# A change to a kernel

A Trainium2 kernel in raw Bass. Each change is traced through the code before it is run; then its result is given, and at the end why.

## The inputs

The reference program's inputs, by name, type and shape:

~~~text
L0_attn_x: float32 [16, 512, 128]
L0_attn_W_in: float32 [128, 512]
L0_attn_W_xp: float32 [256, 129]
L0_attn_W_B: float32 [64, 256]
L0_attn_W_C: float32 [64, 256]
L0_attn_W_out: float32 [256, 128]
L0_attn_D: float32 [256]
L0_attn_A_log: float32 []
L0_ffn_Wg: float32 [8, 128]
L0_ffn_ln_scale: float32 [8, 128]
L0_ffn_ln_bias: float32 [8, 128]
L0_ffn_W1: float32 [8, 128, 32]
L0_ffn_b1: float32 [8, 32]
L0_ffn_W2: float32 [8, 32, 128]
L0_ffn_b2: float32 [8, 128]
L1_attn_Wq: float32 [1024, 128]
L1_attn_Wk: float32 [1024, 128]
L1_attn_Wv: float32 [128, 128]
L1_attn_Wdl: float32 [192, 128]
L1_attn_Wdt: float32 [16, 128]
L1_attn_Wout: float32 [128, 128]
L1_attn_A_log: float32 [16]
L1_attn_dt_bias: float32 [16]
L1_attn_Lp: float32 [16, 12]
L1_attn_ln_g: float32 [128]
L1_attn_ln_b: float32 [128]
L1_ffn_wf: float32 [128, 128]
L1_ffn_uf: float32 [128, 128]
L1_ffn_bf: float32 [128]
L1_ffn_wi: float32 [128, 128]
L1_ffn_ui: float32 [128, 128]
L1_ffn_bi: float32 [128]
L1_ffn_wc: float32 [128, 128]
L1_ffn_uc: float32 [128, 128]
L1_ffn_bc: float32 [128]
L1_ffn_wo: float32 [128, 128]
L1_ffn_uo: float32 [128, 128]
L1_ffn_bo: float32 [128]
L1_ffn_in_c: float32 [128]
~~~

## The kernel

This version passes the check below. Parts that the changes do not touch are left out, as marked.

~~~python
import numpy as np
B, T, D = 16, 512, 128
TILES = T // 128
INNER, STATE = 256, 64
E, HID = 8, 32
H, HS, HD = 16, 64, 8
LEVELS = 10
CHUNK = 32
NODES = 32
EPS = 1e-5
BIG = 1e30
def _weight_columns():
# ... lines 13 to 27 left out
    at, out = 0, {}
# ... lines 29 to 32 left out
def build(nc, x, weights, consts, out):
# ... lines 34 to 37 left out
    ACT, ALU, AX = mybir.ActivationFunctionType, mybir.AluOpType, mybir.AxisListType
    wat, wwidth = _offsets(_weight_columns())
    cat, cwidth = _offsets(_const_columns())
    with ExitStack() as ctx:
        def sb(name, cols, dt=fp32, rows=128):
# ... lines 43 to 47 left out
        kept = wat["WinT"][0]
        W = sb("W", kept)
        K = sb("K", cwidth)
        def w(name, a=0, b=None, rows=128):
            at, width = wat[name]
            t = W if at < kept else gx
            at -= 0 if at < kept else kept
            return t[0:rows, at + a:at + (width if b is None else b)]
        def k(name, a=0, b=None, rows=128):
            at, width = cat[name]
            return K[0:rows, at + a:at + (width if b is None else b)]
        def tile(t, n, width=128):
            return t[:, n * width:(n + 1) * width]
        ident = k("ident")
        MB = sb("MB", INNER)
        MC = sb("MC", INNER)
        Mdelta = sb("Mdelta", 128)
        Gh = sb("Gh", H * 128, fp32r)
        Gl = sb("Gl", H * 128, fp32r)
        GT = sb("GT", H * 128)
        gates_xh = sb("gates_xh", 3 * D, fp32r)
        gates_xl = sb("gates_xl", 3 * D, fp32r)
        bias_u = sb("bias_u", 2)
        neg_a0 = sb("neg_a0", 1)
        neg_a1 = sb("neg_a1", H)
        expert_b = sb("expert_b", E * HID, bf16, 32)
        b2_b = sb("b2_b", D, bf16, 32)
        ones = sb("ones", 1)
# ... lines 76 to 86 left out
        xi = sb("xi", 2 * T)
        y = sb("y", 2 * T)
        th = sb("th", 2 * T)
        gelu = sb("gelu", 2 * T)
        lgT = sb("lgT", T, fp32, 32)
        oh = sb("oh", T, fp32, 32)
        ohT = lgT
        lv = sb("lv", 4 * 128 + 64)
        am = lv[0:32, :]
# ... lines 96 to 99 left out
        mv1 = sb("mv1", TILES * 2)
        sm1 = sb("sm1", 2 * TILES)
# ... lines 102 to 117 left out
        gx = sb("gx", H * T)
        pair = sb("pair", TILES * 512)
# ... lines 120 to 123 left out
        rbit = sb("rbit", 5)
# ... lines 125 to 127 left out
        vbd = sb("vbd", TILES * 512)
# ... lines 129 to 140 left out
        WQ, WK = w("Wq"), w("Wk")
# ... lines 142 to 144 left out
        end_hx = free[0:7] + [tile(GT, n, T) for n in range(4)] + [tile(gx, n, T) for n in range(5)]
        end_res = free[7:14] + [tile(vp, n, T) for n in range(4)] + [tile(gx, n, T) for n in range(5, 9)] + [res[:, :]]
# ... lines 147 to 154 stand in the diff
            c0_ps c1_ps ch0_ready ch1_ready yd0_ready yd1_ready z0_ps z1_ps th0_ready th1_ready
            sz0_ready sz1_ready y0_ready y1_ready u0_ps u1_ps g0_ready g1_ready out0_ps x1_ready
            st1_ready mv1_ready ln1_ready r1_ready xn1_ready x1T_ps x1T_ready x1Th_ready x1Tl_ready vdw_ps vdw_ready hx_stored
# ... lines 158 to 164 left out
        R = {n: sem(n) for n in names}
        def later(i, n=0):
            return not (isinstance(i, int) and i == 0 and n == 0)
        def view(ap, spec, **sizes):
            return ap.rearrange(spec, **sizes)
        def spread(ap, shape):
            return ap.broadcast_to(shape)
# ... lines 172 to 180 stand in the diff
            stages(B - 1, None)
# ... lines 182 to 194 stand in the diff
                src = x[j:j + 1] if isinstance(j, int) else x[bass.ds(j, 1)]
                sp.dma_start(view(xin[:, :], "p (a k d) -> p a k d", a=1, d=D),
# ... lines 197 to 199 left out
            def store_hx(i):
                sp.wait_ge(R["vdw_ready"], 4 * i + 4)
                sp.dma_start(view(row(hx_dram, i), "p (k d) -> p k d", d=D),
                             view(vdw[:, :], "p (k c) -> p k c", k=TILES)[:, :, 304:432]).then_inc(R["hx_stored"], 16)
            def store_res(i):
                sp.wait_ge(R["res_ready"], i + 1)
                sp.dma_start(row(res_dram, i), res[:, :]).then_inc(R["res_stored"], 16)
            def load(group):
                for b in range(*GROUPS[group]):
                    sp.dma_start(end_hx[b], row(hx_dram, b)).then_inc(R[f"end_loaded{group}"], 16)
# ... lines 210 to 216 stand in the diff
                    sp.wait_ge(R["hx_stored"], 16 * (B - 1))
# ... lines 218 to 227 stand in the diff
                        sp.wait_ge(R["end_add"], b + 1)
                        sp.dma_start(view(out[b], "(k p) d -> p k d", p=128),
                                     view(end_hx[b], "p (k d) -> p k d", d=D)).then_inc(R["end_stored"], 16)
                sp.wait_ge(R["res_stored"], 16 * (B - 1))
                sp.wait_ge(R["hx_stored"], 16 * B)
                sp.wait_ge(R["m_ps"], 4 * B)
                sp.wait_ge(R["r_ps"], 4 * B)
                load(1)
                sp.wait_ge(R["s_ps"], 4 * B)
                load(2)
                store(0)
# ... lines 239 to 284 stand in the diff
                    pe.wait_ge(R["g0_ready"], 1)
                pe.wait_ge(R["xn_ready"], j + 1)
# ... lines 287 to 292 stand in the diff
                    pe.wait_ge(R["g1_ready"], 1)
                pe.wait_ge(R["xh_ready"], j + 1)
                for n in range(TILES):
                    mm = pe.transpose(tile(P0[1], n), tile(xh, n), ident)
                mm.then_inc(R["xhT_ps"], 1)
            def logits(j):
                if not isinstance(j, int):
                    pe.wait_ge(R["tg_ready"], j - 1)
                elif j == 1:
# ... lines 302 to 307 stand in the diff
                pe.matmul(P0[bank][:, :], lhs, xnT[:, :], start=True, stop=True).then_inc(R[done], 1)
            def scan_x(j):
                project(j, 1, "xhT_ready", j + 1, w("Win", 0, 128), "xi0_ps")
                project(j, 2, "top1_steps", 7 * j + 1, w("Win", 128, 256), "xi1_ps")
            def scan_b(j):
                project(j, 0, "delta_ready", j + 1, MB[:, 0:128], "b0_ps")
                project(j, 1, "xi0_ready", j + 1, MB[:, 128:256], "b1_ps")
            def scan_c(j, q):
                if q == 0:
                    project(j, 2, "xi1_ready", j + 1, MC[:, 0:128], "c0_ps")
                else:
                    project(j, 0, "bx0_ready", j + 1, MC[:, 128:256], "c1_ps")
            def gate_z(j, q):
                if q == 0:
                    project(j, 1, "bx1_ready", j + 1, w("Win", 256, 384), "z0_ps")
                else:
                    project(j, 2, "ch0_ready", j + 1, w("Win", 384, 512), "z1_ps")
            def gate_u(j, q):
# ... lines 326 to 346 left out
            def turn_x1(j):
# ... lines 348 to 352 left out
                for n in range(TILES):
                    mm = pe.transpose(tile(P1[0], n), tile(xn1, n), ident)
                mm.then_inc(R["x1T_ps"], 1)
            def values(j):
# ... lines 357 to 364 left out
                    pe.matmul(P1[(2 + n) % 5][:, 0:VDW], tile(x1T, n), w("Wvdw"), start=True, stop=True)\
                        .then_inc(R["vdw_ps"], 1)
            def heads(i, a, b):
                for h in range(a, b):
                    if h < 4:
                        pe.wait_ge(R["vdw_ready"], 4 * i + h + 1)
                    else:
# ... lines 372 to 379 stand in the diff
            def running_sums(i):
# ... lines 381 to 383 left out
                for n in range(1, TILES):
                    mm = pe.matmul(P1[2][:, H * n:64], spread(ones[:, 0:1], [128, 128]), g[:, 0:64 - H * n],
                                   start=False, stop=(n == TILES - 1))
                mm.then_inc(R["cgT_ps"], 1)
# ... lines 388 to 481 left out
            def project_out(i):
                pe.wait_ge(R["ytT_ready"], i + 1)
                for n in range(TILES):
                    mm = pe.matmul(tile(P1[1], n), tile(ytT, n), w("WoutT"), start=True, stop=True)
                mm.then_inc(R["wo_ps"], 1)
            def recurrence(i, j, n):
# ... lines 488 to 492 left out
                pe.wait_ge(R[free], B if j is None else j + 1)
# ... lines 494 to 498 left out
            def stages(i, j):
                if j is None:
                    for n in range(3):
                        recurrence(i, j, n)
# ... lines 503 to 509 stand in the diff
                    running_sums(i)
# ... lines 511 to 521 stand in the diff
                    cell_out()
                if i is not None:
                    heads(i, 12, 14)
                if j is not None:
# ... lines 526 to 533 stand in the diff
                    pair_scores(i, 0)
# ... lines 535 to 587 left out
            def cell_out():
                pe.wait_ge(R["c_ready"], B)
                pe.wait_ge(R["tf_ready"], B)
# ... lines 591 to 632 stand in the diff
                    .then_inc(R["ln0_steps"], 1)
                act.wait_ge(R["ln0_steps"], 2 * j + 1)
                act.activation(sm0[:, 4:8], sm0[:, 0:4], ACT.Exp, scale=-0.5).then_inc(R["r0_ready"], 1)
                act.wait_ge(R["vr_steps"], 2 * j + 2)
# ... lines 637 to 647 stand in the diff
                act.activation(xhT[:, :], P0[1][:, :], ACT.Copy).then_inc(R["xhT_ready"], 1)
            def delta(j):
# ... lines 650 to 652 left out
                act.activation(sp0[:, :], P0[0][:, :], ACT.Abs).then_inc(R["sp0_steps"], 1)
                act.wait_ge(R["sp0_steps"], 3 * j + 1)
                act.activation(sp0[:, :], sp0[:, :], ACT.Exp, scale=-1.0).then_inc(R["sp0_steps"], 1)
                act.wait_ge(R["sp0_steps"], 3 * j + 2)
                act.activation(sp0[:, :], sp0[:, :], ACT.Ln, bias=1.0).then_inc(R["sp0_steps"], 1)
            def decay(j):
                act.wait_ge(R["delta_ready"], j + 1)
                act.activation(decay0[:, :], decay0[:, :], ACT.Exp, scale=neg_a0[:, 0:1]).then_inc(R["decay0_ready"], 1)
            def xi_copy(j):
                if later(j):
                    act.wait_ge(R["yd1_ready"], j)
# ... lines 664 to 681 stand in the diff
                    .then_inc(R[ln], 1)
                act.wait_ge(R[ln], i + 1)
                act.activation(sm[:, 4:8], sm[:, 0:4], ACT.Exp, scale=-0.5).then_inc(R[done], 1)
            def rstd2(i):
                rstd(i, mv2[:, :], sm2, "mv2_ready", "ln2_ready", "r2_ready")
            def turned1(i):
                if later(i):
                    act.wait_ge(R["lev_ps"], 4 * i)
                act.wait_ge(R["x1T_ps"], i + 1)
                act.activation(x1T[:, :], P1[0][:, :], ACT.Copy).then_inc(R["x1T_ready"], 1)
            def high_part(i):
                if later(i):
                    act.wait_ge(R["g_ps"], i)
                act.wait_ge(R["x1T_ps"], i + 1)
                act.activation(x1Th[:, :], P1[0][:, :], ACT.Copy).then_inc(R["x1Th_ready"], 1)
            def values(i):
# ... lines 698 to 778 left out
            def recurrence(i, n):
                ps, done = (("f_ps", "tf_ready"), ("i_ps", "ti_ready"), ("g_ps", "tg_ready"))[n]
                act.wait_ge(R[ps], i + 1)
                act.activation((tf, ti, tg)[n][:, :], P0[n][:, :], ACT.Tanh, bias=w("gate_b", n, n + 1),
                               scale=(0.5, 0.5, 1.0)[n]).then_inc(R[done], 1)
            def end_tanh(b):
                act.wait_ge(R["end_sum"], b + 1)
                act.activation(end_hx[b], end_hx[b], ACT.Tanh).then_inc(R["end_tanh"], 1)
            def stages(i, j):
# ... lines 788 to 791 left out
                if i is not None:
                    if j is None:
                        gate_logs(i)
                    heads(i, 0, 2)
                    if j is not None:
# ... lines 797 to 803 stand in the diff
                if j is None:
                    gelus()
# ... lines 806 to 810 left out
                if j is not None:
                    delta(j)
                if i is not None:
# ... lines 814 to 821 stand in the diff
                    heads(i, 12, 14)
                    if later(i):
# ... lines 824 to 831 stand in the diff
                    left_halves(i, 0, 2)
# ... lines 833 to 835 left out
# ... lines 836 to 842 stand in the diff
                        end_tanh(b)
                if j is not None:
                    rstd(j, mv1[:, :], sm1, "mv1_ready", "ln1_ready", "r1_ready")
# ... lines 846 to 856 left out
            def after():
                for b in range(*GROUPS[2]):
# ... lines 859 to 918 stand in the diff
                                           rbit[:, level - 1:level], ALU.mult))
                step(dve.scalar_tensor_tensor(own_coef[:, 0:5], ones_to[:, 1:6], -2.0, ones_to[:, 0:5], ALU.mult, ALU.add))
                step(dve.tensor_copy(own_coef[:, 5:6], ones_to[:, 5:6]))
# ... lines 922 to 938 stand in the diff
                last.then_inc(R[mv_ready], 1)
            def normalise(dst, src, mv, r):
                for n in range(TILES):
                    last = dve.tensor_scalar(tile(dst, n), tile(src, n), mv[:, 2 * n:2 * n + 1], r[:, n:n + 1],
                                             ALU.subtract, ALU.mult)
                return last
            def norm0(j):
# ... lines 946 to 955 left out
            def second_norm0(j):
                dve.wait_ge(R["q0_ready"], j + 1)
                dve.tensor_tensor(sm0[:, 24:28], sm0[:, 20:24], sm0[:, 4:8], ALU.mult).then_inc(R["rr_ready"], 1)
                if later(j):
                    dve.wait_ge(R["xhT_ps"], j)
                dve.wait_ge(R["rr_ready"], j + 1)
                normalise(xh, xin, mv0, sm0[:, 24:28]).then_inc(R["xh_ready"], 1)
            def turn_logits(j):
                dve.wait_ge(R["logit_ps"], j + 1)
                dve.transpose(lgT[:, :], P0[2][0:32, :]).then_inc(R["top1_steps"], 1)
# ... lines 966 to 992 left out
            def delta(j):
                dve.wait_ge(R["sp0_steps"], 3 * j + 3)
                if later(j):
                    dve.wait_ge(R["h1_ready"], j)
                dve.scalar_tensor_tensor(decay0[:, :], P0[0][:, :], 0.0, sp0[:, :], ALU.max, ALU.add)\
                    .then_inc(R["delta_ready"], 1)
            def scan_inputs(j):
                if later(j):
                    dve.wait_ge(R["out0_ps"], j)
                for q, bank in ((0, 0), (1, 1)):
                    dve.wait_ge(R[f"b{q}_ps"], j + 1)
                    dve.wait_ge(R[f"xi{q}_ready"], j + 1)
                    dve.tensor_tensor(tile(y, q, T), P0[bank][:, :], tile(xi, q, T), ALU.mult)\
                        .then_inc(R[f"bx{q}_ready"], 1)
# ... lines 1007 to 1028 left out
            def sum0(j):
                dve.wait_ge(R["out0_ps"], j + 1)
                if later(j):
                    dve.wait_ge(R["res_init"], j)
                dve.tensor_tensor(x1[:, :], P0[2][:, :], xin[:, :], ALU.add).then_inc(R["x1_ready"], 1)
            def norm1(i):
                dve.wait_ge(R["x1_ready"], i + 1)
                stats(x1, st1, mv1, "st1_ready", "mv1_ready", i)
                dve.wait_ge(R["r1_ready"], i + 1)
                if later(i):
                    dve.wait_ge(R["skip_ready"], i)
                    dve.wait_ge(R["r_ps"], 4 * i)
                normalise(xn1, x1, mv1, sm1[:, 4:8]).then_inc(R["xn1_ready"], 1)
            def low_part(i):
                dve.wait_ge(R["x1Th_ready"], i + 1)
                dve.tensor_tensor(x1Tl[:, :], x1T[:, :], x1Th[:, :], ALU.subtract).then_inc(R["x1Tl_ready"], 1)
# ... lines 1045 to 1201 left out
            def recurrence(i):
# ... lines 1203 to 1211 left out
                dve.scalar_tensor_tensor(cell[:, :], tf[:, :], 0.5, ti[:, :], ALU.mult, ALU.add).then_inc(R["c_ready"], 1)
            def cell_out():
                dve.wait_ge(R["cp_ps"], 1)
                dve.tensor_tensor(view(c_out[:, :], "p (k d) -> p k d", d=D), view(P0[0][:, :], "p (k d) -> p k d", d=D),
                                  spread(w("bo").unsqueeze(1), [128, TILES, D]), ALU.add).then_inc(R["cp_ready"], 1)
            def end_add(b):
                dve.wait_ge(R["end_tanh"], b + 1)
                if b == B - 1:
# ... lines 1220 to 1230 stand in the diff
                    if later(i):
# ... lines 1232 to 1276 left out
                if i is not None:
                    own_heads(i, 2)
                    level_sum(i, 2)
# ... lines 1280 to 1288 stand in the diff
                if i is not None:
# ... lines 1290 to 1295 left out
            def after():
                for b in range(GROUPS[2][0]):
                    end_add(b)
                attention_out(B - 1)
                stats2(B - 1)
                for b in range(GROUPS[2][0], B - 1):
# ... lines 1302 to 1308 stand in the diff
                pool.wait_ge(R["x1_ready"], j + 1)
                if later(j):
                    pool.wait_ge(R["res_stored"], 16 * j)
# ... lines 1312 to 1318 stand in the diff
                    pool.tensor_tensor(pw, pw, spread(cgt[:, H * n:H * n + H].unsqueeze(2), [128, H, CHUNK]), ALU.subtract)\
                        .then_inc(R["diff_ready"], 1)
            def level_values(i):
# ... lines 1322 to 1324 left out
                at = 0
                for n, runs in enumerate((((0, 5),), ((0, 3), (4, 1)), ((0, 4),), ((0, 3),))):
                    v = view(vdw[:, VDW * n:VDW * n + 128], "p (h e) -> p h e", e=HD)
                    bt = view(beta[:, 80 * n:80 * n + 80], "p (s h) -> p s h", h=H)
                    for slot, count in runs:
                        last = pool.tensor_tensor(view(vp[:, at:at + 128 * count], "p (s h e) -> p s h e", s=count, e=HD),
                                                  spread(v.unsqueeze(1), [128, count, H, HD]),
                                                  spread(bt[:, slot:slot + count].unsqueeze(3), [128, count, H, HD]),
                                                  ALU.mult)
# ... lines 1334 to 1340 stand in the diff
            def finish(i):
                pool.wait_ge(R["n_ready"], i + 1)
                pool.tensor_tensor(view(skip[:, :], "p (k d) -> p k d", d=D), view(skip[:, :], "p (k d) -> p k d", d=D),
                                   spread(w("lng").unsqueeze(1), [128, TILES, D]), ALU.mult).then_inc(R["ng_ready"], 1)
                pool.wait_ge(R["ng_ready"], i + 1)
                pool.tensor_tensor(res[:, :], res[:, :], skip[:, :], ALU.add).then_inc(R["res_ready"], 1)
# ... lines 1347 to 1354 stand in the diff
                    finish(i - 1)
                residual(i)
                keep_skip(i)
                if j is None:
                    pool.wait_ge(R["cp_ready"], 1)
                    for group, (a, b) in enumerate(GROUPS):
# ... lines 1361 to 1367 stand in the diff
def _pack(columns, parts):
    at, width = _offsets(columns)
# ... lines 1370 to 1373 left out
def _consts():
# ... lines 1375 to 1379 left out
    right = np.zeros((128, NODES), np.float32)
    at = 0
    for level in range(5, 0, -1):
        size = 1 << level
        for m in range(CHUNK // size):
            inside = (q // size == m)
            first = q % size < size // 2
# ... lines 1387 to 1401 left out
    expert = np.zeros((8, E * HID), np.float32)
# ... lines 1403 to 1423 left out
    rows = lambda v, n=128: _np.repeat(v.reshape(1, -1), n, 0)
    heads = lambda v: _np.concatenate([_columns_of(v[:H * HS // 2], HS), _columns_of(v[H * HS // 2:], HS)], 0)
# ... lines 1426 to 1458 left out
~~~

## The check

Each version is built for the chip and then run in the instruction-level simulator with its race detector on. The run must end, and the outputs must be finite and agree with the reference within bounds. A version can fail by a data race, a semaphore race, a deadlock, NaN or inf, wrong values, a read of memory that it has not written, or a refusal by the build. The simulator fills memory that was never written with NaN and refuses most reads of bytes that still belong to an earlier tile.

## Change 1, to the kernel above

~~~diff
--- before.py
+++ after.py
@@ -147,8 +147,7 @@
         c_out = sp0
         P0 = [psum(f"p0_{n}") for n in range(3)]
         P1 = [psum(f"p1_{n}") for n in range(5)]
-        names = """loaded heads_loaded folded basis setup_ps setup_ev setup_done G_ps G_ready Gh_ready Gl_ready
-            gates_xh_ready gates_xl_ready
+        names = """ident_loaded front_loaded products_loaded consts_loaded heads_loaded loaded folded setup_ps setup_ev bias_ready G_ps G_ready Gh_ready Gl_ready gates_xh_ready gates_xl_ready
             x_loaded st0_ready mv0_ready ln0_steps r0_ready vr_steps q0_ready rr_ready xn_ready xh_ready
             xnT_ps xhT_ps xnT_ready xhT_ready logit_ps top1_steps ohT_ready delta_ps sp0_steps delta_ready decay0_ready
             xi0_ps xi1_ps xi0_ready xi1_ready b0_ps b1_ps bx0_ready bx1_ready h0_ready h1_ready
@@ -172,9 +171,8 @@
         def head_bank(h):
             return P1[(2 + h) % 5] if h < 4 else P1[(3, 4, 0)[(h - 4) % 3]]
         block = ctx.enter_context(nc.Block())
-        def schedule(eng, stages, before, after):
-            before()
-            stages(None, 0)
+        def schedule(eng, first, stages, after):
+            first()
             stages(0, 1)
             with eng.Fori(1, B - 1) as i:
                 stages(i, i + 1)
@@ -182,13 +180,15 @@
             after()
         @block.sync
         def _(sp):
-            def before():
+            def first():
                 load_x(0)
-                first = wat["Wq"][0]
-                sp.dma_start(gx[:, 0:first - kept], weights[:, kept:first]).then_inc(R["loaded"], 16)
-                sp.dma_start(K[:, :], consts).then_inc(R["loaded"], 16)
-                sp.dma_start(W[:, :], weights[:, 0:kept]).then_inc(R["loaded"], 16)
-                sp.dma_start(gx[:, first - kept:wwidth - kept], weights[:, first:wwidth]).then_inc(R["heads_loaded"], 16)
+                heads, rest, front = wat["Wq"][0], cat["sel6"][0], wat["Wvdw"][0]
+                sp.dma_start(K[:, 0:rest], consts[:, 0:rest]).then_inc(R["ident_loaded"], 16)
+                sp.dma_start(W[:, 0:front], weights[:, 0:front]).then_inc(R["front_loaded"], 16)
+                sp.dma_start(gx[:, 0:heads - kept], weights[:, kept:heads]).then_inc(R["products_loaded"], 16)
+                sp.dma_start(K[:, rest:cwidth], consts[:, rest:cwidth]).then_inc(R["consts_loaded"], 16)
+                sp.dma_start(gx[:, heads - kept:wwidth - kept], weights[:, heads:wwidth]).then_inc(R["heads_loaded"], 16)
+                sp.dma_start(W[:, front:kept], weights[:, front:kept]).then_inc(R["loaded"], 16)
             def load_x(j):
                 if later(j):
                     sp.wait_ge(R["x1_ready"], j)
@@ -210,7 +210,7 @@
                     if b < B - 1:
                         sp.dma_start(end_res[b], row(res_dram, b)).then_inc(R[f"end_loaded{group}"], 16)
             def stages(i, j):
-                if i is not None and j is not None:
+                if j is not None:
                     load_x(j)
                 if j is None:
                     sp.wait_ge(R["res_stored"], 16 * (B - 2))
@@ -218,10 +218,9 @@
                     sp.wait_ge(R["x1_ready"], B)
                     sp.wait_ge(R["u1_ps"], B)
                     load(0)
-                if i is not None:
-                    if later(i):
-                        store_res(i - 1)
-                    store_hx(i)
+                if later(i):
+                    store_res(i - 1)
+                store_hx(i)
             def after():
                 def store(group):
                     for b in range(*GROUPS[group]):
@@ -239,46 +238,84 @@
                 store(1)
                 store(2)
                 sp.wait_ge(R["end_stored"], 16 * B)
-            schedule(sp, stages, before, after)
+            schedule(sp, first, stages, after)
         @block.tensor
         def _(pe):
-            def before():
-                pe.wait_ge(R["loaded"], 48)
-                for n, half in enumerate(("B", "C")):
-                    rows = slice(64 * n, 64 * n + 64)
-                    for q in range(2):
-                        mm = pe.matmul(P0[n][:, 256 * q:256 * q + 256],
-                                       w("WxpT", 128 * q, 128 * q + 128)[rows, :], w("WBC")[rows, :],
-                                       start=True, stop=True)
+            def delta_weights():
+                pe.wait_ge(R["front_loaded"], 16)
+                pe.wait_ge(R["products_loaded"], 16)
+                for q in range(2):
+                    mm = pe.matmul(P1[1][:, 0:128], w("WinT", 128 * q, 128 * q + 128),
+                                   spread(w("wdelta", q, q + 1), [128, 128]), start=(q == 0), stop=(q == 1))
                 mm.then_inc(R["setup_ps"], 1)
+            def expert_bias():
                 for e in range(E):
                     mm = pe.matmul(P1[0][32 * (e % 4):32 * (e % 4) + 32, e // 4:e // 4 + 1],
                                    w("W1", HID * e, HID * e + HID), w("lnb", e, e + 1), start=True, stop=True)
                 mm.then_inc(R["setup_ps"], 1)
-                for q in range(2):
-                    mm = pe.matmul(P1[1][:, 0:128], w("WinT", 128 * q, 128 * q + 128),
-                                   spread(w("wdelta", q, q + 1), [128, 128]), start=(q == 0), stop=(q == 1))
+            def inner_products():
+                for n in range(2):
+                    rows = slice(64 * n, 64 * n + 64)
+                    for q in range(2):
+                        mm = pe.matmul(P1[3 + n][:, 256 * q:256 * q + 256],
+                                       w("WxpT", 128 * q, 128 * q + 128)[rows, :], w("WBC")[rows, :],
+                                       start=True, stop=True)
                 mm.then_inc(R["setup_ps"], 1)
-                pe.wait_ge(R["setup_ev"], 2)
+            def scan_weights():
+                pe.wait_ge(R["setup_ev"], 4)
                 for n in range(2):
                     for q in range(2):
-                        mm = pe.matmul(P1[2][:, 256 * n:256 * n + 256], w("WinT", 128 * q, 128 * q + 128),
-                                       tile(xi, n, 512)[:, 256 * q:256 * q + 256], start=(q == 0), stop=(q == 1))
-                mm.then_inc(R["setup_ps"], 1)
-                pe.wait_ge(R["setup_done"], 3)
-            def fold_heads(a, b):
-                pe.wait_ge(R["heads_loaded"], 16)
-                for m in range(a, b):
-                    g, lhs, rhs = m // 2, (WQ, WK)[m % 2], (WK, WQ)[m % 2]
-                    if m >= 5:
-                        pe.wait_ge(R["G_ready"], m - 4)
-                    for a in range(4):
-                        h = 4 * g + a
-                        rows, cols = slice(HS * (h // 8), HS * (h // 8) + HS), slice(D * (h % 8), D * (h % 8) + D)
-                        mm = pe.matmul(P1[m % 5][:, 128 * a:128 * a + 128], lhs[rows, cols], rhs[rows, cols],
-                                       start=True, stop=True)
-                    mm.then_inc(R["G_ps"], 1)
-            def turn_x(j):
+                        mm = pe.matmul(P1[2 - n][:, 0:256], w("WinT", 128 * q, 128 * q + 128),
+                                       tile(y, n, 512)[:, 256 * q:256 * q + 256], start=(q == 0), stop=(q == 1))
+                    mm.then_inc(R["setup_ps"], 1)
+            def fold_heads(order, m):
+                bank = (0, 1, 3, 4)[order % 4]
+                if order < 4:
+                    pe.wait_ge(R["heads_loaded"], 16)
+                    if order == 0:
+                        pe.wait_ge(R["bias_ready"], 1)
+                    else:
+                        pe.wait_ge(R["setup_ev"], 6 if order == 1 else 4)
+                else:
+                    pe.wait_ge(R["G_ready"], order - 3)
+                g, lhs, rhs = m // 2, (WQ, WK)[m % 2], (WK, WQ)[m % 2]
+                for a in range(4):
+                    h = 4 * g + a
+                    rows, cols = slice(HS * (h // 8), HS * (h // 8) + HS), slice(D * (h % 8), D * (h % 8) + D)
+                    mm = pe.matmul(P1[bank][:, 128 * a:128 * a + 128], lhs[rows, cols], rhs[rows, cols],
+                                   start=True, stop=True)
+                mm.then_inc(R["G_ps"], 1)
+            def first():
+                pe.wait_ge(R["ident_loaded"], 16)
+                turn_xn(0)
+                delta_weights()
+                logits(0)
+                turn_xh(0)
+                pe.wait_ge(R["setup_ev"], 3)
+                deltas(0)
+                expert_bias()
+                inner_products()
+                scan_x(0)
+                fold_heads(0, 0)
+                scan_weights()
+                pe.wait_ge(R["setup_ev"], 5)
+                scan_b(0)
+                pe.wait_ge(R["setup_ev"], 6)
+                scan_c(0, 0)
+                fold_heads(1, 2)
+                scan_c(0, 1)
+                gate_z(0, 0)
+                fold_heads(2, 4)
+                gate_z(0, 1)
+                fold_heads(3, 6)
+                gate_u(0, 0)
+                gate_u(0, 1)
+                out0(0)
+                for g in range(4):
+                    fold_heads(4 + g, 2 * g + 1)
+                turn_x1(0)
+                values(0)
+            def turn_xn(j):
                 if not isinstance(j, int):
                     pe.wait_ge(R["tf_ready"], j - 1)
                 elif j == 1:
@@ -287,6 +324,7 @@
                 for n in range(TILES):
                     mm = pe.transpose(tile(P0[0], n), tile(xn, n), ident)
                 mm.then_inc(R["xnT_ps"], 1)
+            def turn_xh(j):
                 if not isinstance(j, int):
                     pe.wait_ge(R["ti_ready"], j - 1)
                 elif j == 1:
@@ -302,6 +340,7 @@
                     pe.wait_ge(R["x1_ready"], 1)
                 pe.wait_ge(R["xnT_ready"], j + 1)
                 pe.matmul(P0[2][0:32, :], w("WgT"), xnT[:, :], start=True, stop=True).then_inc(R["logit_ps"], 1)
+            def deltas(j):
                 pe.matmul(P0[0][:, :], Mdelta[:, :], xnT[:, :], start=True, stop=True).then_inc(R["delta_ps"], 1)
             def project(j, bank, free, value, lhs, done):
                 pe.wait_ge(R[free], value)
@@ -372,8 +411,8 @@
                         pe.wait_ge(R["gx_copied"], 16 * i + h - 2)
                     if h == 0:
                         pe.wait_ge(R["x1Tl_ready"], i + 1)
-                        if not later(i):
-                            pe.wait_ge(R["Gl_ready"], 1)
+                    if not later(i) and h % 8 == 0:
+                        pe.wait_ge(R["Gl_ready"], h // 8 + 1)
                     pe.matmul(head_bank(h)[:, :], tile(Gl, h), x1Th[:, :], start=True, stop=False)
                     pe.matmul(head_bank(h)[:, :], tile(Gh, h), x1Tl[:, :], start=False, stop=False)
                     pe.matmul(head_bank(h)[:, :], tile(Gh, h), x1Th[:, :], start=False, stop=True).then_inc(R["gx_ps"], 1)
@@ -503,7 +542,8 @@
                 if i is not None:
                     heads(i, 0, 4)
                 if j is not None:
-                    turn_x(j)
+                    turn_xn(j)
+                    turn_xh(j)
                 if i is not None:
                     heads(i, 4, 6)
                     heads(i, 6, 7)
@@ -511,11 +551,10 @@
                     heads(i, 7, 8)
                 if j is not None:
                     logits(j)
+                    deltas(j)
                 if i is not None:
                     left_ends(i)
                     heads(i, 8, 12)
-                else:
-                    fold_heads(0, 5)
                 if j is not None:
                     scan_x(j)
                 else:
@@ -526,8 +565,6 @@
                     scan_b(j)
                 if i is not None:
                     heads(i, 14, H)
-                else:
-                    fold_heads(5, 8)
                 if j is not None:
                     scan_c(j, 0)
                 if i is not None:
@@ -591,42 +628,68 @@
                 for n in range(TILES):
                     mm = pe.matmul(tile(P0[0], n), tile(cell, n), w("uo"), start=True, stop=True)
                 mm.then_inc(R["cp_ps"], 1)
-            schedule(pe, stages, before, lambda: None)
+            schedule(pe, first, stages, lambda: None)
         @block.scalar
         def _(act):
             def logs():
                 act.preload_act_table_set("natural_log_exp_and_others")
             def gelus():
                 act.preload_act_table_set("gelu_and_others")
-            def before():
+            def scan_weights():
+                for n, dst in enumerate((MB, MC)):
+                    act.wait_ge(R["setup_ps"], 4 + n)
+                    act.activation(dst[:, :], P1[2 - n][:, 0:256], ACT.Copy).then_inc(R["setup_ev"], 1)
+            def fold_heads(order, m):
+                act.wait_ge(R["G_ps"], order + 1)
+                act.activation(tile((pair, GT)[m % 2], m // 2, 512), P1[(0, 1, 3, 4)[order % 4]][:, :], ACT.Copy,
+                               scale=HS ** -0.5).then_inc(R["G_ready"], 1)
+            def heads_high_part():
+                act.wait_ge(R["G_ready"], 4)
+                for half in range(2):
+                    act.activation(tile(Gh, half, 1024), tile(pair, half, 1024), ACT.Copy).then_inc(R["Gh_ready"], 1)
+            def first():
                 logs()
                 rstd0(0)
-                act.wait_ge(R["loaded"], 48)
+                act.wait_ge(R["front_loaded"], 16)
                 act.activation(neg_a0[:, :], w("A0"), ACT.Exp).then_inc(R["setup_ev"], 1)
-                act.activation(neg_a1[:, :], w("A1"), ACT.Exp).then_inc(R["setup_done"], 1)
+                act.wait_ge(R["setup_ev"], 1)
+                act.mul(neg_a0[:, :], neg_a0[:, :], -1.0).then_inc(R["setup_ev"], 1)
+                turned_n(0)
                 act.wait_ge(R["setup_ps"], 1)
+                act.activation(Mdelta[:, :], P1[1][:, 0:128], ACT.Copy).then_inc(R["setup_ev"], 1)
+                turned_h(0)
+                delta(0)
+                act.wait_ge(R["setup_ps"], 3)
                 for n in range(2):
-                    cp = act.activation(tile(xi, n, 512), P0[n][:, :], ACT.Copy)
+                    cp = act.activation(tile(y, n, 512), P1[3 + n][:, :], ACT.Copy)
                 cp.then_inc(R["setup_ev"], 1)
-                act.wait_ge(R["setup_ps"], 3)
-                act.activation(Mdelta[:, :], P1[1][:, 0:128], ACT.Copy).then_inc(R["setup_ev"], 1)
-                act.wait_ge(R["setup_ps"], 4)
-                act.activation(MB[:, :], P1[2][:, 0:256], ACT.Copy).then_inc(R["setup_ev"], 1)
-                act.activation(MC[:, :], P1[2][:, 256:512], ACT.Copy).then_inc(R["setup_ev"], 1)
-                act.mul(w("uo"), w("uo"), 0.5).then_inc(R["setup_ev"], 1)
-                act.wait_ge(R["setup_ev"], 6)
-                act.mul(neg_a0[:, :], neg_a0[:, :], -1.0).then_inc(R["setup_done"], 1)
-            def fold_heads(a, b):
-                if a == 0:
-                    act.wait_ge(R["heads_loaded"], 16)
-                    act.activation(gates_xh[:, :], w("gates_x"), ACT.Copy).then_inc(R["gates_xh_ready"], 1)
-                for m in range(a, b):
-                    act.wait_ge(R["G_ps"], m + 1)
-                    act.activation(tile((pair, GT)[m % 2], m // 2, 512), P1[m % 5][:, :], ACT.Copy, scale=HS ** -0.5)\
-                        .then_inc(R["G_ready"], 1)
-                if b == 8:
-                    act.wait_ge(R["G_ready"], 8)
-                    act.activation(Gh[:, :], pair[:, :], ACT.Copy).then_inc(R["Gh_ready"], 1)
+                xi_copy(0)
+                act.wait_ge(R["setup_ev"], 2)
+                decay(0)
+                fold_heads(0, 0)
+                scan_weights()
+                gelus()
+                fold_heads(1, 2)
+                gate_tanh(0, 0)
+                fold_heads(2, 4)
+                gate_tanh(0, 1)
+                fold_heads(3, 6)
+                gate_gelu(0, 0)
+                gate_gelu(0, 1)
+                logs()
+                act.wait_ge(R["heads_loaded"], 16)
+                act.activation(gates_xh[:, :], w("gates_x"), ACT.Copy).then_inc(R["gates_xh_ready"], 1)
+                heads_high_part()
+                act.wait_ge(R["loaded"], 16)
+                act.activation(neg_a1[:, :], w("A1"), ACT.Exp).then_inc(R["setup_ev"], 1)
+                act.mul(w("uo"), w("uo"), 0.5)
+                fold_heads(4, 1)
+                fold_heads(5, 3)
+                rstd(0, mv1[:, :], sm1, "mv1_ready", "ln1_ready", "r1_ready")
+                fold_heads(6, 5)
+                fold_heads(7, 7)
+                turned1(0)
+                high_part(0)
             def rstd0(j):
                 act.wait_ge(R["mv0_ready"], j + 1)
                 act.activation(sm0[:, 0:4], view(mv0[:, :], "p (k s) -> p k s", s=2)[:, :, 1], ACT.Ln, bias=EPS)\
@@ -637,11 +700,12 @@
                 act.activation(sm0[:, 16:20], sm0[:, 12:16], ACT.Ln, bias=EPS).then_inc(R["ln0_steps"], 1)
                 act.wait_ge(R["ln0_steps"], 2 * j + 2)
                 act.activation(sm0[:, 20:24], sm0[:, 16:20], ACT.Exp, scale=-0.5).then_inc(R["q0_ready"], 1)
-            def turned(j):
+            def turned_n(j):
                 if later(j):
                     act.wait_ge(R["z1_ps"], j)
                 act.wait_ge(R["xnT_ps"], j + 1)
                 act.activation(xnT[:, :], P0[0][:, :], ACT.Copy).then_inc(R["xnT_ready"], 1)
+            def turned_h(j):
                 if later(j):
                     act.wait_ge(R["u1_ps"], j)
                 act.wait_ge(R["xhT_ps"], j + 1)
@@ -664,18 +728,17 @@
                 for q, bank in ((0, 1), (1, 2)):
                     act.wait_ge(R[f"xi{q}_ps"], j + 1)
                     act.activation(tile(xi, q, T), P0[bank][:, :], ACT.Copy).then_inc(R[f"xi{q}_ready"], 1)
-            def gates0(j):
-                for q, bank in ((0, 1), (1, 2)):
-                    if later(j):
-                        act.wait_ge(R[f"y{q}_ready"], j)
-                    act.wait_ge(R[f"z{q}_ps"], j + 1)
-                    act.activation(tile(th, q, T), P0[bank][:, :], ACT.Tanh, scale=0.5).then_inc(R[f"th{q}_ready"], 1)
+            def gate_tanh(j, q):
                 if later(j):
+                    act.wait_ge(R[f"y{q}_ready"], j)
+                act.wait_ge(R[f"z{q}_ps"], j + 1)
+                act.activation(tile(th, q, T), P0[1 + q][:, :], ACT.Tanh, scale=0.5).then_inc(R[f"th{q}_ready"], 1)
+            def gate_gelu(j, q):
+                if q == 0 and later(j):
                     act.wait_ge(R["out0_ps"], j)
-                for q in range(2):
-                    act.wait_ge(R[f"u{q}_ps"], j + 1)
-                    act.activation(tile(gelu, q, T), P0[q][:, :], ACT.Gelu, bias=bias_u[:, q:q + 1])\
-                        .then_inc(R[f"g{q}_ready"], 1)
+                act.wait_ge(R[f"u{q}_ps"], j + 1)
+                act.activation(tile(gelu, q, T), P0[q][:, :], ACT.Gelu, bias=bias_u[:, q:q + 1])\
+                    .then_inc(R[f"g{q}_ready"], 1)
             def rstd(i, mv, sm, ready, ln, done):
                 act.wait_ge(R[ready], i + 1)
                 act.activation(sm[:, 0:4], view(mv, "p (k s) -> p k s", s=2)[:, :, 1], ACT.Ln, bias=EPS)\
@@ -797,7 +860,8 @@
                         gate_logs(i)
                     heads(i, 2, 4)
                 if j is not None:
-                    turned(j)
+                    turned_n(j)
+                    turned_h(j)
                 if i is not None:
                     heads(i, 4, 6)
                     lam_logs(i)
@@ -814,8 +878,6 @@
                     heads(i, 8, 10)
                     level_decay(i)
                     heads(i, 10, 12)
-                else:
-                    fold_heads(0, 5)
                 if j is not None:
                     xi_copy(j)
                 if i is not None:
@@ -824,8 +886,6 @@
                         rstd2(i - 1)
                 if j is not None:
                     decay(j)
-                if i is None:
-                    fold_heads(5, 8)
                 if i is not None:
                     heads(i, 14, H)
                     pair_distance(i)
@@ -836,7 +896,10 @@
                     node_matrices(i)
                 gelus()
                 if j is not None:
-                    gates0(j)
+                    gate_tanh(j, 0)
+                    gate_tanh(j, 1)
+                    gate_gelu(j, 0)
+                    gate_gelu(j, 1)
                     logs()
                 else:
                     for b in range(GROUPS[2][0]):
@@ -859,60 +922,51 @@
                     end_tanh(b)
                 logs()
                 rstd2(B - 1)
-            schedule(act, stages, before, after)
+            schedule(act, first, stages, after)
         @block.vector
         def _(dve):
-            def before():
-                norm0(0)
-                second_norm0(0)
-                dve.wait_ge(R["loaded"], 48)
+            steps = [0]
+            def step(ins):
+                steps[0] += 1
+                ins.then_inc(R["folded"], 1)
+                dve.wait_ge(R["folded"], steps[0])
+            def expert_weights():
+                step(dve.tensor_copy(expert_b[:, :], k("expert", rows=32)))
+                dve.wait_ge(R["setup_ps"], 2)
+                dve.tensor_tensor(bias_u[:, :], P1[0][:, 0:2], w("b1"), ALU.add).then_inc(R["bias_ready"], 1)
+                w1 = view(w("W1"), "p (e h) -> p e h", e=E)
+                step(dve.tensor_tensor(w1, w1, spread(w("lns").unsqueeze(2), [128, E, HID]), ALU.mult))
+                step(dve.tensor_scalar(w("Wout0"), w("Wout0"), 0.5, None, ALU.mult))
+            def expert_sums():
                 b2 = w("b2", rows=32)
-                steps = [0]
-                def step(ins):
-                    steps[0] += 1
-                    ins.then_inc(R["folded"], 1)
-                    dve.wait_ge(R["folded"], steps[0])
-                part, rest = am[:, 0:128], am[:, 128:256]
-                step(dve.memset(am[:, 256:384], 0.0))
+                part, rest = th[0:32, 0:128], th[0:32, 128:256]
+                step(dve.memset(th[0:32, 256:384], 0.0))
                 for n in range(3):
                     step(dve.tensor_copy(b2_b[:, :], b2 if n == 0 else rest))
                     step(dve.tensor_copy(part, b2_b[:, :]))
-                    step(dve.tensor_tensor(rest, b2 if n == 0 else rest, part, ALU.subtract))
-                    step(dve.scalar_tensor_tensor(am[:, 256:384], part, k("b2_part", n, n + 1, 32), am[:, 256:384],
+                    if n < 2:
+                        step(dve.tensor_tensor(rest, b2 if n == 0 else rest, part, ALU.subtract))
+                    step(dve.scalar_tensor_tensor(th[0:32, 256:384], part, k("b2_part", n, n + 1, 32), th[0:32, 256:384],
                                                   ALU.mult, ALU.add))
-                step(dve.tensor_copy(b2_b[:, :], am[:, 256:384]))
-                step(dve.tensor_copy(expert_b[:, :], k("expert", rows=32)))
-                step(dve.memset(oh[:, :], 0.0))
-                step(dve.memset(ones[:, :], 1.0))
+                step(dve.tensor_copy(b2_b[:, :], th[0:32, 256:384]))
+            def later_weights():
                 step(dve.tensor_tensor_scan(upto[:, :], spread(ones[:, 0:1], [128, 128]), ident, 0.0, ALU.mult, ALU.add))
-                dve.wait_ge(R["setup_ps"], 2)
-                step(dve.tensor_tensor(bias_u[:, :], P1[0][:, 0:2], w("b1"), ALU.add))
-                w1 = view(w("W1"), "p (e h) -> p e h", e=E)
-                step(dve.tensor_tensor(w1, w1, spread(w("lns").unsqueeze(2), [128, E, HID]), ALU.mult))
+                dve.wait_ge(R["loaded"], 16)
                 dl = w("Wvdw", 128, 288)
                 step(dve.tensor_tensor(dl, dl, w("Lp"), ALU.mult))
-                step(dve.tensor_scalar(w("Wout0"), w("Wout0"), 0.5, None, ALU.mult))
                 step(dve.tensor_scalar(w("gates_c"), w("gates_c"), 0.5, None, ALU.mult))
                 step(dve.tensor_scalar(w("gate_b", 0, 2), w("gate_b", 0, 2), 0.5, None, ALU.mult))
                 step(dve.tensor_scalar(cell[:, :], spread(w("c0"), [128, T]), 2.0, None, ALU.mult))
-                dve.wait_ge(R["setup_done"], 1)
-                step(dve.tensor_scalar(neg_a1[:, :], neg_a1[:, :], -1.0, None, ALU.mult))
-                dve.sem_inc(R["setup_done"], 1)
-                dve.wait_ge(R["setup_done"], 3)
             def node_vectors():
-                steps = [0]
-                def step(ins):
-                    steps[0] += 1
-                    ins.then_inc(R["basis"], 1)
-                    dve.wait_ge(R["basis"], steps[0])
                 step(dve.transpose(left_t[:, :], k("left")))
                 step(dve.tensor_reduce(member[:, :], view(left_t[:, :], "p (c n) -> p n c", c=4), AX.X, ALU.add))
                 step(dve.tensor_tensor(member[:, :], member[:, :], k("right"), ALU.add))
                 at = 0
                 for level in range(5, 0, -1):
                     count = CHUNK >> level
-                    step(dve.tensor_reduce(rbit[:, level - 1:level], k("right", at, at + count), AX.X, ALU.add))
+                    last = dve.tensor_reduce(rbit[:, level - 1:level], k("right", at, at + count), AX.X, ALU.add)
                     at += count
+                step(last)
                 step(dve.memset(ones_to[:, 0:1], 1.0))
                 for level in range(1, 6):
                     step(dve.tensor_tensor(ones_to[:, level:level + 1], ones_to[:, level - 1:level],
@@ -922,17 +976,44 @@
                 left = view(k("left"), "p (c s) -> p c s", c=4)
                 step(dve.scalar_tensor_tensor(left, spread(k("own_chunk").unsqueeze(2), [128, 4, CHUNK]), k("diag", 31, 32),
                                               left, ALU.mult, ALU.add))
-            def heads_low_part():
+            def gates_low_part():
+                dve.wait_ge(R["setup_ev"], 7)
+                step(dve.tensor_scalar(neg_a1[:, :], neg_a1[:, :], -1.0, None, ALU.mult))
                 dve.wait_ge(R["gates_xh_ready"], 1)
                 dve.tensor_tensor(gates_xl[:, :], w("gates_x"), gates_xh[:, :], ALU.subtract).then_inc(R["gates_xl_ready"], 1)
-                dve.wait_ge(R["Gh_ready"], 1)
-                dve.tensor_tensor(Gl[:, :], pair[:, :], Gh[:, :], ALU.subtract).then_inc(R["Gl_ready"], 1)
+            def heads_low_part(half):
+                dve.wait_ge(R["Gh_ready"], half + 1)
+                dve.tensor_tensor(tile(Gl, half, 1024), tile(pair, half, 1024), tile(Gh, half, 1024), ALU.subtract)\
+                    .then_inc(R["Gl_ready"], 1)
+            def first():
+                norm0(0)
+                second_norm0(0)
+                step(dve.memset(ones[:, :], 1.0))
+                step(dve.memset(oh[:, :], 0.0))
+                dve.wait_ge(R["consts_loaded"], 16)
+                turn_logits(0)
+                top1(0)
+                delta(0)
+                expert_weights()
+                expert_sums()
+                scan_inputs(0)
+                scans(0)
+                gate0(0, 0)
+                gate0(0, 1)
+                later_weights()
+                node_vectors()
+                gates_low_part()
+                sum0(0)
+                norm1(0)
+                heads_low_part(0)
+                low_part(0)
+                heads_low_part(1)
             def stats(src, st, mv, st_ready, mv_ready, i):
                 for n in range(TILES):
                     last = dve.bn_stats(st[:, 6 * n:6 * n + 6], tile(src, n))
                 last.then_inc(R[st_ready], 1)
                 if not isinstance(i, int):
-                    dve.wait_ge(R["loaded"], 48)
+                    dve.wait_ge(R["loaded"], 16)
                 dve.wait_ge(R[st_ready], i + 1)
                 for n in range(TILES):
                     last = dve.bn_aggr(mv[:, 2 * n:2 * n + 2], st[:, 6 * n:6 * n + 6])
@@ -1220,11 +1301,11 @@
                     dve.wait_ge(R["res_ready"], B)
                 dve.tensor_tensor(end_hx[b], end_hx[b], end_res[b], ALU.add).then_inc(R["end_add"], 1)
             def stages(i, j):
-                if i is not None and j is not None:
+                if j is not None:
                     norm0(j)
                 if i is not None:
                     gate_inputs(i)
-                if i is not None and j is not None:
+                if j is not None:
                     second_norm0(j)
                 if i is not None:
                     gates1(i)
@@ -1280,9 +1361,6 @@
                     pair_weights(i, 3)
                     tile_sum(i, 2)
                     level_sum(i, 3)
-                if i is None:
-                    heads_low_part()
-                    node_vectors()
                 if j is not None:
                     sum0(j)
                     norm1(j)
@@ -1302,7 +1380,7 @@
                     end_add(b)
                 norm2(B - 1)
                 end_add(B - 1)
-            schedule(dve, stages, before, after)
+            schedule(dve, first, stages, after)
         @block.gpsimd
         def _(pool):
             def residual(j):
@@ -1312,7 +1390,7 @@
                 pool.tensor_tensor(view(res[:, :], "p (k d) -> p k d", d=D), view(x1[:, :], "p (k d) -> p k d", d=D),
                                    spread(w("lnbias").unsqueeze(1), [128, TILES, D]), ALU.add).then_inc(R["res_init"], 1)
             def pair_differences(i):
-                pool.wait_ge(R["loaded"], 48)
+                pool.wait_ge(R["loaded"], 16)
                 pool.wait_ge(R["cgrow_ready"], i + 1)
                 for n in range(TILES):
                     pw = view(tile(pair, n, 512), "p (m t) -> p m t", t=CHUNK)
@@ -1334,7 +1412,7 @@
                         at += 128 * count
                 last.then_inc(R["vp_ready"], 1)
             def keep_skip(i):
-                pool.wait_ge(R["loaded"], 48)
+                pool.wait_ge(R["loaded"], 16)
                 if later(i):
                     pool.wait_ge(R["ob_ready"], i)
                 pool.tensor_copy(skip[:, :], xn1[:, :]).then_inc(R["skip_ready"], 1)
@@ -1347,8 +1425,6 @@
             def end_sum(b):
                 pool.tensor_tensor(end_hx[b], end_hx[b], c_out[:, :], ALU.add).then_inc(R["end_sum"], 1)
             def stages(i, j):
-                if i is None:
-                    return
                 pair_differences(i)
                 level_values(i)
                 if later(i):
@@ -1361,7 +1437,8 @@
                         pool.wait_ge(R[f"end_loaded{group}"], 16 * (2 * (b - a) - (b == B)))
                         for n in range(a, b):
                             end_sum(n)
-            schedule(pool, stages, lambda: pool.memset(vbd[:, :], 0.0).then_inc(R["vbd_zero"], 1), lambda: finish(B - 1))
+            schedule(pool, lambda: pool.memset(vbd[:, :], 0.0).then_inc(R["vbd_zero"], 1),
+                     stages, lambda: finish(B - 1))
 def _columns_of(a, rows=128):
     n = a.shape[0] // rows
     return a.reshape(n, rows, -1).transpose(1, 0, 2).reshape(rows, -1)
~~~

### Trace

1. The hunks, in order.
   - Names: adds `ident_loaded front_loaded products_loaded consts_loaded bias_ready`; drops `basis`, `setup_done`.
   - `schedule`: calls `first()` in place of `before(); stages(None, 0)`.
   - SP: six loads, each with its own semaphore.
   - PE: setup matmuls move to P1[1], P1[0], P1[3..4], P1[2] and P1[1]. `fold_heads(order, m)` cycles banks (0,1,3,4), even m first. `first()` interleaves them with stage 0. `turn_x` and `logits` are split.
   - `heads` waits `Gl_ready` 1 at h=0 and 2 at h=8.
   - ACT: scratch `y` replaces `xi`; Gh in two halves; `gates0` split.
   - DVE: one `step` counter; scratch `th` replaces `am`; fewer waits in `node_vectors`; Gl in halves.
   - Pool and `stats`: `loaded` 48 becomes 16; stage guards removed.

2. Loads. Each new semaphore gets one DMA worth 16, so "wait 16" means all of its data landed; no two transfers share a count. PE waits `ident_loaded` before transposing, and `front_loaded` and `products_loaded` in `delta_weights`. DVE waits `consts_loaded`. It reads `ident` only in `later_weights`, after `logit_ps`, which follows PE's ident wait. DVE's first read of W is after `setup_ps` 2, behind PE's front and products waits. The tail of W (`gates_c`, `c0`, `A1`) is read after "wait_ge(R["loaded"], 16)" on DVE and ACT, and Pool's first stage instruction waits it too. The column lists are left out, so whether `A0`, `b2` and `wdelta` lie before `Wvdw` cannot be read; nothing printed contradicts it.

3. `setup_ev` comes from ACT alone: neg_a0 Exp 1, mul 2, Mdelta 3, `y` copies 4, MB 5, MC 6, neg_a1 7. `setup_ps` comes from PE alone: delta 1, bias 2, products 3, MB 4, MC 5. ACT waits 1, 3, 4, 5 and PE waits 3, 4, 5, 6, each matching its producer. The Trainium skill's GPSIMD-free engines here have strict order: its PSUM page says ScalarE and VectorE queues are strict FIFO and matmuls complete in program order. An increment on the last of a run covers the run.

4. Could `first()` deadlock? PE transposes xn after DVE's `norm0`; ACT copies xnT; PE does the delta weights and logits; DVE's `second_norm0` needs only ACT's `rstd0`. ACT's Mdelta copy precedes `turned_h`. PE waits `setup_ev` 3, then `deltas`; ACT makes three sp0 steps; DVE `delta(0)` follows. PE's second `scan_x` waits `top1_steps` 1, from `turn_logits`. PE `fold_heads(0, 0)` waits `bias_ready`, which comes after `delta(0)` on DVE and needs `setup_ps` 2, already issued. ACT then reaches `scan_weights` with `G_ps` 1 met. No cycle up to here.

5. Onwards: PE c0 needs `xi1_ready`, issued earlier on ACT. Fold 1 needs `setup_ev` 6; c1 needs `bx0_ready`. ACT after fold 1 wants z0, then fold 2, z1, fold 3, the same order as PE. DVE `gates_low_part` waits `setup_ev` 7, which ACT reaches after the gelus; PE issues u1 without needing that DVE step. ACT then waits `G_ps` 5 and 6 after `out0`, and `rstd` needs DVE's `sum0`, which those do not block. Folds 7 and 8 need only `G_ready` 3 and 4. The chain ends.

6. Are P1 banks overwritten while being read? P1[1]: Mdelta read at `setup_ev` 3, rewritten after 4; MC read at 6, then fold 1 waits 6. P1[0]: DVE's bias read gives `bias_ready`, waited by fold 0. P1[3] and P1[4]: ACT reads end at `setup_ev` 4, waited by folds 2 and 3. Folds 4 to 7 wait `G_ready` 1 to 4, the same banks' evacuations. P1[2]: MB is read at 5, and PE waits 5.

7. `turn_x1(0)` writes P1[0], last read by ACT at `G_ready` 5. Its input `xn1` follows `r1_ready`, and ACT issued `rstd` after folds 4 and 5. `values(0)` writes P1[2], P1[3], P1[4], P1[0]; `turned1(0)`, which makes x1T, stands after fold 7 on ACT, so P1[3] and P1[4] are free if it waits `x1T_ready`; those wait lines are left out, but its operand x1T requires that order.

8. Scratch `y`: ACT fills it (`setup_ev` 4), PE reads it in `scan_weights`, and DVE rewrites it after `b0_ps`, whose matmul is later on PE. Scratch `th`: DVE uses it in `expert_sums`; ACT writes it after `z0_ps`. z0 waits `bx1_ready`, from DVE after `expert_sums`. Both closed. Skipping the third `rest` subtraction drops a value never read again.

9. `Gh_ready` used to require `G_ready` 8 and now requires 4. Could PE read GT too early? Head 0 waits `x1Tl_ready`; DVE's `low_part` waits `x1Th_ready`, and `high_part(0)` on ACT follows `fold_heads(7, 7)`. All GT copies precede head 0's first matmul.

10. Gh and Gl: half 0 holds columns 0 to 1023, heads 0 to 7; half 1 holds 8 to 15. `pair` slices 0 to 3 are m = 0, 2, 4, 6, complete at `G_ready` 4. Pool overwrites `pair` after `cgrow_ready`, which depends on gates that DVE computes after `heads_low_part(1)`, as far as the printed stage order shows.

11. Folded weights lost `setup_done`. W1, Wout0, expert_b and b2_b are finished on DVE before `bx0_ready`, waited by c1, ahead of PE's `gate_u` and `out0`. `bias_u` precedes fold 0, hence `u0_ps`. `Wvdw` scaling precedes `sum0` on DVE and so `xn1_ready`. `uo` has no increment, but later ACT increments cover it before `cell_out`. ACT's `decay(0)` has "wait_ge(R["setup_ev"], 2)" for neg_a0. neg_a1 is negated after 7.

12. `node_vectors`: the five `rbit` reductions write different columns and read constants, so no wait is owed between them; `step(last)` orders the product loop. `ones` and `oh` are set with `step` before use. The transposed `k("left")` is read before its in-place rewrite, with steps between.

13. Matmul legality: `inner_products` keeps each 64-row half in its own bank, so different row tiles do not share one. Each accumulation group (q = 0, 1) closes before another starts in its bank. The loop's split functions keep the old order and their j==1 waits. Semaphores grow by three net; the full list is not printed.

14. No fault is found. The riskiest loosened wait is `Gh_ready`, which now requires only `G_ready` 4; PE's GT read stays covered by `x1Th_ready` behind fold 7. What remains uncertain is the hidden column order for the split loads, and hidden aliases. The forecast is that the check is passed.

Verdict before the run: it passes the check (chance of passing: 80 in 100).

### Result

The version passed the check. It also gave the right result on a Trainium2 chip.

## Why change 1 passed

A near version failed with a data race:

~~~text
PsumBankConflict: PSUM bank conflict (core 0): Activation READ(p1_2) and the earlier PE WRITE(p1_2) both use PSUM bank 5, partitions 0-31, and nothing orders them: the earlier instruction is PE instruction #34 and engine Activation is only synchronized with PE instructions through #32.
Prior Instruction I-220 :  PE Matmult out=[dt.float32@p1_2_set+256:[[512, 128], [1, 256]]] in=[dt.float32@y_set+768:[[1024, 128], [1, 256]], dt.float32@gx_set+128:[[8192, 128], [1, 128]]] start_tensor_calc=False stop_tensor_calc=True tile_size=(128, 128) tile_position=(0, 0)  update:S[setup_ps]++1
[cut]
~~~

From that version to this one:

~~~diff
--- before.py
+++ after.py
@@ -266,5 +266,5 @@
                 for n in range(2):
                     for q in range(2):
-                        mm = pe.matmul(P1[2][:, 256 * n:256 * n + 256], w("WinT", 128 * q, 128 * q + 128),
+                        mm = pe.matmul(P1[2 - n][:, 0:256], w("WinT", 128 * q, 128 * q + 128),
                                        tile(y, n, 512)[:, 256 * q:256 * q + 256], start=(q == 0), stop=(q == 1))
                     mm.then_inc(R["setup_ps"], 1)
@@ -276,5 +276,5 @@
                         pe.wait_ge(R["bias_ready"], 1)
                     else:
-                        pe.wait_ge(R["setup_ev"], 3 if order == 1 else 4)
+                        pe.wait_ge(R["setup_ev"], 6 if order == 1 else 4)
                 else:
                     pe.wait_ge(R["G_ready"], order - 3)
@@ -639,5 +639,5 @@
                 for n, dst in enumerate((MB, MC)):
                     act.wait_ge(R["setup_ps"], 4 + n)
-                    act.activation(dst[:, :], P1[2][:, 256 * n:256 * n + 256], ACT.Copy).then_inc(R["setup_ev"], 1)
+                    act.activation(dst[:, :], P1[2 - n][:, 0:256], ACT.Copy).then_inc(R["setup_ev"], 1)
             def fold_heads(order, m):
                 act.wait_ge(R["G_ps"], order + 1)
~~~

The easiest place to break is `scan_weights`. On PE, `mm.then_inc(R["setup_ps"], 1)` now follows each half. ACT therefore starts copying MB at `setup_ps` 4, while PE may still be running the matmuls of n=1. What keeps this right is `P1[2 - n][:, 0:256]`: MB is accumulated in P1[2] and MC in P1[1], so ACT's read and PE's write are in different banks.

The near version put both halves in P1[2], at `256 * n`. Its message names the write at `p1_2_set+256` with input `y_set+768`, which is n=1, q=1. The conflicting ACT read is the MB copy: the MC copy waits for `setup_ps` 5, the increment that write #34 itself makes, while the message has ACT synchronized with PE only through #32. The columns are disjoint, yet the bank and partitions 0-31 are shared. The message gives this rule, and the Trainium skill's PSUM page agrees: two engines collide by bank and quadrant, not by address.

In the original kernel both halves also shared P1[2], but one increment after both halves protected the copies.

Moving MC to P1[1] needs two orderings. The Mdelta copy, `setup_ev` 3, ends before PE's wait for 4. Fold 1, which reuses P1[1], waits for 6, after the MC copy. `first()` already waits for 6 before `scan_c(0, 0)`.

The trace in hindsight. The forecast was right. One step slips in a label: step 5 says "Folds 7 and 8", but the folds are numbered 0 to 7, as step 6 has them, so the folds that wait for `G_ready` 3 and 4 are 6 and 7. Its conclusion is not affected. Step 6 decided it: it tracks Mdelta, MB and MC through P1[1] and P1[2] and finds the waits for 4, 5 and 6. It covers reuse after each copy. It never asks whether ACT's MB copy can overlap PE's n=1 matmuls, which is the near version's fault; only the banks it lists separate the two.

Step 2 left open whether `A0`, `b2` and `wdelta` lie ahead of `Wvdw`; step 7 rested on an unseen wait in `values`, and step 10 on unseen lines behind `cgrow_ready`. The pass shows no failure from the split loads or from those orderings in the run made.

To carry over. When one completion increment is split so that a consumer engine can start on the first half, check that the second half is written to another PSUM bank, since disjoint columns of one bank and quadrant still collide. Then check who last read the new bank and who reuses it next.
